# A change to a kernel

A Trainium2 kernel in raw Bass. Each change is traced through the code before it is run; then its result is given, and at the end why.

## The inputs

From the reference program:

~~~python
kernel_name = 'mk_gnn_resnorm_d4_gnn_r64_59b76c'
~~~

The reference program's inputs, by name, type and shape:

~~~text
x: float32 [10000, 512]
src: int32 [5000]
dst: int32 [5000]
L0_gnn_W1: float32 [512, 512]
L0_gnn_b1: float32 [512]
L0_gnn_W2: float32 [512, 512]
L0_gnn_b2: float32 [512]
L1_gnn_W_l: float32 [512, 512]
L1_gnn_b_l: float32 [512]
L1_gnn_W_r: float32 [512, 512]
L1_gnn_gamma: float32 [512]
L1_gnn_beta: float32 [512]
L2_gnn_W1: float32 [512, 1024]
L2_gnn_a_src1: float32 [4, 256]
L2_gnn_a_dst1: float32 [4, 256]
L2_gnn_b1: float32 [1024]
L2_gnn_W2: float32 [1024, 1024]
L2_gnn_a_src2: float32 [4, 256]
L2_gnn_a_dst2: float32 [4, 256]
L2_gnn_b2: float32 [1024]
L2_gnn_Wfc: float32 [1024, 512]
L2_gnn_bfc: float32 [512]
L3_gnn_W: float32 [512, 512]
L3_gnn_b: float32 [512]
L3_gnn_gamma: float32 [512]
L3_gnn_beta: float32 [512]
~~~

## The kernel

This version passes the check below. Parts that the changes do not touch are left out, as marked.

~~~python
from contextlib import ExitStack
import concourse.bass as bass
from concourse import mybir
F32 = mybir.dt.float32
F16 = mybir.dt.float16
I32 = mybir.dt.int32
ALU = mybir.AluOpType
ACT = mybir.ActivationFunctionType
AX = mybir.AxisListType
ds = bass.ds
P = 128
D = 512
HC = 1024
HEADS = 4
C = HC // HEADS
S = 4
# ... lines 17 to 22 left out
W_SCALE = 256.0
# ... lines 24 to 27 left out
CARRY_IN = (0, 96)
CARRY_OUT = (96, 0)
W_GIN1, W_GIN2, W_SAGE_L, W_SAGE_R, W_GAT1, W_GAT2, W_FC, W_GCN = 0, 1, 2, 3, 4, 6, 10, 12
UNITS = 13
# ... lines 32 to 37 stand in the diff
        self.edges = edges
        self.groups = -(-nodes // (2 * GROUP)) * 2
        self.padded = self.groups * GROUP
        self.sent = self.padded - 1
        self.edge_cols = -(-(edges + 1) // P)
        self.edge_rows = self.edge_cols * P
        self.tiles = -(-edges // (4 * EDGES)) * 4
# ... lines 45 to 48 left out
class Signal:
    def __init__(self, sem, base):
        self.sem, self.base = sem, base
    def at(self, n):
        return self.base + n
class Signals:
    def __init__(self, nc, ctx):
        self.nc, self.ctx, self.sems, self.total, self.raised = nc, ctx, {}, {}, []
    def take(self, name, total, software=False):
        if name not in self.sems:
            self.sems[name] = self.ctx.enter_context(self.nc.semaphore(name))
            self.total[name] = 0 if software else 1
            if not software:
                self.raised.append(self.sems[name])
        s = Signal(self.sems[name], self.total[name])
        self.total[name] += total
        return s
    def raise_all(self, eng, which):
        for sem in self.raised[which::5]:
            eng.sem_inc(sem, 1)
    def pair(self, name, total, software=False):
        return [self.take(f"{name}{u}", total, software) for u in range(2)]
    def four(self, name, total, software=False):
        return [self.take(f"{name}{v}", total, software) for v in range(4)]
class Steps:
    def __init__(self, sig):
        self.sig, self.first, self.n = sig, 0, 0
    def begin(self, first):
        self.first, self.n = first, 0
    def mark(self, ins):
        ins.then_inc(self.sig.sem, 1)
        self.n += 1
        return self.sig.at(self.first + self.n)
def settle(eng, kn):
    eng.sem_inc(kn.passed, 1)
# ... lines 84 to 90 left out
def following(i, u):
    return i + u, 1 - u
def in_quads(eng, n, body):
    if n > 4:
        with eng.Fori(0, n // 4 - 1) as i:
            for v in range(4):
                body(i, v, 4)
    for v in range(4):
        body(n // 4 - 1, v, 3 - v)
def after(i, v, by):
    return i + (v + by) // 4, (v + by) % 4
def in_two(i, v):
    return i * 2 + v // 2, v % 2
class Kernel:
    def __init__(self, nc, ctx, dims, dram):
        self.nc, self.ctx, self.d, self.dram = nc, ctx, dims, dram
        self.sig = Signals(nc, ctx)
        self.stages = []
# ... lines 109 to 112 left out
        def sb(name, shape, dt):
            return ctx.enter_context(nc.sbuf_tensor(name, shape, dt))
        self.ident = sb("ident", [P, P], F32)
        self.ones = sb("ones", [P, P], F32)
        self.w_hi = sb("w_hi", [P, UNITS, 4 * D], F16)
        self.w_lo = sb("w_lo", [P, UNITS, 4 * D], F16)
        self.wa_hi = sb("wa_hi", [P, 12, 2 * HEADS], F16)
# ... lines 120 to 124 left out
        self.same = sb("same", [P, d.tiles * P], F16)
        self.dst_f = sb("dst_f", [P, d.tiles], F32)
        self.src_i = sb("src_i", [P, d.tiles], I32)
        self.dst_i = sb("dst_i", [P, d.tiles], I32)
        self.final_i = sb("final_i", [P, d.tiles], I32)
        self.count = sb("count", [P, d.tiles], F32)
        self.mean_scale = sb("mean_scale", [P, d.tiles], F32)
        self.dinv = sb("dinv_sb", [P, d.tiles], F32)
        self.src_dinv = sb("src_dinv", [P, d.tiles], F32)
        self.bn_scale = sb("bn_scale", [P, 4], F32)
        self.bn_shift = sb("bn_shift", [P, 4], F32)
        self.bn_stats = sb("bn_stats", [P, 4, 2 * 6 * (d.groups // 2)], F32)
        self.minus_half = sb("minus_half", [P, d.tiles], F32)
        self.eps = sb("eps", [P, S], F32)
        self.bank = [ctx.enter_context(nc.psum_tensor(f"bank{n}", [P, D], F32)) for n in range(8)]
    def weights(self, lo, unit, k, n, width):
        w = self.w_lo if lo else self.w_hi
        per = 4 * D // width
        at = (k % per) * width + n * D
        return w[:, unit + k // per, at:at + D]
    def buffer(self, mem, name, shape, dt):
        self.buffers += 1
        return mem.enter_context(self.nc.sbuf_tensor(f"{name}_{self.buffers}", shape, dt))
    def add(self, stage):
        self.stages.append(stage)
    def run(self):
        nc = self.nc
        meet = self.meet
# ... lines 153 to 160 stand in the diff
                if which in stage:
                    stage[which](eng)
                eng.drain().then_inc(meet, 1)
                eng.wait_ge(meet, 5 * (n + 2))
# ... lines 165 to 179 left out
def split_product(pe, out, stationary, moving, chunks):
    for k in range(chunks):
        s_hi, s_lo = stationary(k)
        m_hi, m_lo = moving(k)
        last = k == chunks - 1
        pe.matmul(out, s_lo, m_hi, start=(k == 0), stop=False)
# ... lines 186 to 260 stand in the diff
        g = nc.gpsimd
        g.memset(blank[:, 0:HC], 0.0)
        a = st.mark(g.memset(kn.ones[:], 1.0))
        st.mark(g.memset(kn.ident[:], 0.0))
        g.memset(kn.eps[:], EPS)
# ... lines 266 to 286 stand in the diff
            pool.indirect_dma_start(dram["sorted"], bass.IndirectOffsetOnAxis(ap=place[:, j:j + 1], axis=0),
                                    pairs[:, j, :], None)\
                .then_inc((sorted_first[j] if j < 2 else sorted_out).sem, 16)
        pool.wait_ge(sorted_out.sem, sorted_out.at(16 * (J - 1)))
# ... lines 291 to 358 stand in the diff
    mem = ExitStack()
    def sb(name, shape, dt):
        return kn.buffer(mem, name, shape, dt)
# ... lines 362 to 364 left out
    spread = [sb(f"spread{u}", [P, P], F32) for u in range(2)]
    same_f = [sb(f"same_f{u}", [P, P], F32) for u in range(2)]
    one = [sb(f"one{u}", [P, 1], F32) for u in range(2)]
# ... lines 368 to 373 stand in the diff
    row_done = kn.sig.pair("row_done", T // 2)
    same_done = kn.sig.pair("same_done", T // 2)
    same_f_done = kn.sig.pair("same_f_done", T // 2)
    count_done = kn.sig.pair("count_done", T // 2)
    carried = kn.sig.pair("carried", T // 2)
    counts = take("counts", T)
    ends = take("ends", 6)
    def rows(first, partitions, step, n):
        base = dram["sorted"]
        return bass.AP(base.tensor, base.offset + 2 * first, [[2, partitions], [2 * step, n], [1, 4]])
    def sync(sp):
        sp.dma_start(rec[1:96], rows(1, 95, EDGES, T)).then_inc(rec_in.sem, 16)
        sp.dma_start(rec[97:128], rows(96, 31, EDGES, T)).then_inc(rec_in.sem, 16)
        for u in range(2):
            for p, first in ((CARRY_IN[u], u * EDGES), (CARRY_OUT[u], (u + 1) * EDGES)):
                sp.dma_start(rec[p:p + 1, u:T:2, :], rows(first, 1, 2 * EDGES, T // 2)).then_inc(rec_in.sem, 16)
    def vector(dve):
        v = nc.vector
        dve.wait_ge(rec_in.sem, rec_in.at(16 * 6))
        v.tensor_copy(kn.dst_f[:], rec[:, :, 1]).then_inc(cols.sem, 1)
# ... lines 394 to 397 left out
        v.tensor_tensor(equal_next[:], kn.dst_f[:], next_f[:], ALU.is_equal).then_inc(cols.sem, 1)
        dve.wait_ge(cols.sem, cols.at(5))
        v.scalar_tensor_tensor(out=kn.final_i[:], in0=equal_next[:], scalar=float(FAR), in1=kn.dst_f[:],
                               op0=ALU.mult, op1=ALU.add).then_inc(cols.sem, 1)
        dve.wait_ge(cols.sem, cols.at(6))
        for u in range(2):
            v.memset(kn.final_i[CARRY_IN[u]:CARRY_IN[u] + 1, u:T:2], FAR).then_inc(cols.sem, 1)
        for u in range(2):
# ... lines 406 to 424 stand in the diff
        v.tensor_scalar(kn.dinv[:], kn.count[:], 1.0, None, ALU.add).then_inc(ends.sem, 1)
        dve.wait_ge(ends.sem, ends.at(1))
        v.reciprocal(kn.mean_scale[:], tmp[:]).then_inc(ends.sem, 1)
    def gpsimd(pool):
# ... lines 429 to 440 stand in the diff
def edge_sum_stage(kn, rows_dram, in_scale, out_scale):
    nc, d, dram, take, pair, four = kn.nc, kn.d, kn.dram, kn.sig.take, kn.sig.pair, kn.sig.four
    T, H, Q = d.tiles, d.tiles // 2, d.tiles // 4
    AHEAD = 3
    mem = ExitStack()
    def several(n, name, shape, dt):
        return [kn.buffer(mem, f"{name}{u}", shape, dt) for u in range(n)]
    rows = several(4, "e_rows", [P, D], F32)
    gather_at = several(4, "e_gather_at", [P, 1], I32)
    lhs = several(2, "e_lhs", [P, P], F32)
    out = several(2, "e_out", [P, D], F32)
    final_at = several(2, "e_final_at", [P, 1], I32)
    total = [kn.bank[u] for u in range(2)]
# ... lines 454 to 456 left out
    lhs_ready = pair("lhs_ready", H)
    carried = pair("carried", H)
    summed = pair("summed", H)
    evacuated = pair("evacuated", H)
    start = take("start", 1)
    def gpsimd(pool):
        g = nc.gpsimd
        def gather(i, v, n):
            j, u = in_two(i, v)
            if not (isinstance(i, int) and i == 0):
                pool.wait_ge(summed[u].sem, summed[u].at(j - 1))
            g.tensor_copy(gather_at[v][:], kn.src_i[:, ds(i * 4 + v, 1)]).then_inc(indexed.sem, 1)
# ... lines 469 to 474 left out
        def tile(i, v, left):
            t = i * 4 + v
            j, u = in_two(i, v)
            n = t + 1 + AHEAD + t if left >= AHEAD else T + t
            if left >= AHEAD:
                gather(*after(i, v, AHEAD), n)
            pool.wait_ge(scattered[u].sem, scattered[u].at(j * 16))
            g.tensor_copy(final_at[u][:], kn.final_i[:, ds(t, 1)]).then_inc(indexed.sem, 1)
            pool.wait_ge(indexed.sem, indexed.at(n + 1))
            pool.wait_ge(evacuated[u].sem, evacuated[u].at(j + 1))
            settle(pool, kn)
            pool.indirect_dma_start(dram["sum"], bass.IndirectOffsetOnAxis(ap=final_at[u][:], axis=0),
                                    out[u][:], None, bounds_check=d.nodes - 1, oob_is_err=False)\
                .then_inc(scattered[u].sem, 16)
        for v in range(AHEAD):
            gather(0, v, v + 1)
        in_quads(pool, T, tile)
# ... lines 492 to 523 stand in the diff
            j, u = in_two(i, v)
            pe.wait_ge(lhs_ready[u].sem, lhs_ready[u].at(j + 1))
            pe.wait_ge(carried[u].sem, carried[u].at(j + 1))
            pe.wait_ge(evacuated[u].sem, evacuated[u].at(j))
            pe.matmul(total[u][:], lhs[u][:], rows[v][:], start=True, stop=True).then_inc(summed[u].sem, 1)
        in_quads(pe, T, tile)
    mem.close()
    return {"gpsimd": gpsimd, "vector": vector, "scalar": scalar, "tensor": tensor}
def degree_stage(kn):
    nc, d, dram, take = kn.nc, kn.d, kn.dram, kn.sig.take
    T = d.tiles
    dinv_out = take("dinv_out", 16 * T, software=True)
    dinv_in = take("dinv_in", 16 * T, software=True)
    fixed = take("fixed", 2)
    def gpsimd(pool):
        for t in range(T):
            pool.indirect_dma_start(dram["dinv"], bass.IndirectOffsetOnAxis(ap=kn.final_i[:, t:t + 1], axis=0),
                                    kn.dinv[:, t:t + 1], None, bounds_check=d.nodes - 1, oob_is_err=False)\
                .then_inc(dinv_out.sem, 16)
        pool.wait_ge(dinv_out.sem, dinv_out.at(16 * T))
        for t in range(T):
            pool.indirect_dma_start(kn.src_dinv[:, t:t + 1], None, dram["dinv"],
                                    bass.IndirectOffsetOnAxis(ap=kn.src_i[:, t:t + 1], axis=0),
                                    bounds_check=d.padded - 1, oob_is_err=False).then_inc(dinv_in.sem, 16)
        pool.wait_ge(dinv_in.sem, dinv_in.at(16 * T))
        for u in range(2):
            nc.gpsimd.memset(kn.src_dinv[CARRY_IN[u]:CARRY_IN[u] + 1, u:T:2], 1.0).then_inc(fixed.sem, 1)
        pool.wait_ge(fixed.sem, fixed.at(2))
    return {"gpsimd": gpsimd}
def edge_attention_stage(kn, rows_dram, logits_dram):
    nc, d, dram, take, pair, four = kn.nc, kn.d, kn.dram, kn.sig.take, kn.sig.pair, kn.sig.four
    T, H, Q = d.tiles, d.tiles // 2, d.tiles // 4
    AHEAD = 3
    mem = ExitStack()
# ... lines 558 to 561 left out
    K = HEADS
# ... lines 563 to 568 left out
    spread = two("a_spread", [P, K, P], F32)
# ... lines 570 to 574 left out
    lhs = two("a_lhs", [P, K, P], F32)
# ... lines 576 to 580 left out
    total = [[kn.bank[2 * u], kn.bank[2 * u + 1]] for u in range(2)]
    row_ps = [kn.bank[4 + u][:].rearrange("p (h q) -> p h q", h=K) for u in range(2)]
# ... lines 583 to 592 left out
    row_done = pair("row_done", H)
    shift_ready = pair("shift_ready", H)
    weighed = pair("weighed", H)
    lhs_ready = pair("lhs_ready", H)
    den_done = pair("den_done", H)
    summed = pair("summed", H)
# ... lines 599 to 602 left out
    def gpsimd(pool):
        g = nc.gpsimd
        def gather(i, v, n):
            t = i * 4 + v
            j, u = in_two(i, v)
            if not (isinstance(i, int) and i == 0):
                pool.wait_ge(summed[u].sem, summed[u].at(j - 1))
            g.tensor_copy(gather_at[v][:], kn.src_i[:, ds(t, 1)]).then_inc(indexed.sem, 1)
            g.tensor_copy(dst_at[v][:], kn.dst_i[:, ds(t, 1)]).then_inc(indexed.sem, 1)
# ... lines 612 to 620 left out
        def tile(i, v, left):
            t = i * 4 + v
            j, u = in_two(i, v)
            n = (t + 1 + AHEAD) * 2 + t if left >= AHEAD else 2 * T + t
            if left >= AHEAD:
                gather(*after(i, v, AHEAD), n)
            pool.wait_ge(scattered[u].sem, scattered[u].at(j * 16))
            g.tensor_copy(final_at[u][:], kn.final_i[:, ds(t, 1)]).then_inc(indexed.sem, 1)
            pool.wait_ge(indexed.sem, indexed.at(n + 1))
            pool.wait_ge(evacuated[u].sem, evacuated[u].at(j + 1))
            settle(pool, kn)
            pool.indirect_dma_start(dram["sum_gat"], bass.IndirectOffsetOnAxis(ap=final_at[u][:], axis=0),
                                    out[u][:], None, bounds_check=d.nodes - 1, oob_is_err=False)\
                .then_inc(scattered[u].sem, 16)
# ... lines 635 to 639 left out
    def vector(dve):
        v = nc.vector
        v.memset(total[1][0][0:1, :], 0.0).then_inc(start.sem, 1)
# ... lines 643 to 714 left out
    def scalar(act):
# ... lines 716 to 721 left out
        def tile(i, v, left):
# ... lines 723 to 733 left out
            for h in range(K):
                ins = act.activation(out[u][:, h * C:(h + 1) * C],
                                     total[u][h // 2][:, (h % 2) * C:(h % 2 + 1) * C], ACT.Copy,
                                     scale=rden[u][:, h:h + 1])
# ... lines 738 to 768 left out
        self.kn, self.nc, n = kn, kn.nc, kn.d.groups
# ... lines 770 to 793 left out
def gin_stage(kn):
    nc, d, dram, take, pair = kn.nc, kn.d, kn.dram, kn.sig.take, kn.sig.pair
    G, H = d.groups, d.groups // 2
    mem = ExitStack()
# ... lines 798 to 815 left out
    hi_done = take("hi_done", 4 * G)
    lo_done = take("lo_done", 4 * G)
# ... lines 818 to 821 left out
    prod = take("prod", S * G)
# ... lines 823 to 825 left out
    def sync(sp):
        def load(i, u):
            sp.wait_ge(rows_out[u].sem, rows_out[u].at(i * S))
            sp.dma_start(x[u][:], node_rows(dram["x"], i, u)).then_inc(x_in[u].sem, 16)
            sp.wait_ge(stored[u].sem, stored[u].at(i * 16))
            sp.dma_start(z[u][:], node_rows(dram["sum"], i, u)).then_inc(sum_in[u].sem, 16)
        def group(i, u, last):
            if not last:
                load(*following(i, u))
            sp.wait_ge(rows_out[u].sem, rows_out[u].at(i * S + S))
            sp.dma_start(node_rows(dram["x1"], i, u), z[u][:]).then_inc(stored[u].sem, 16)
        load(0, 0)
        in_pairs(sp, G, group)
        for u in range(2):
            sp.wait_ge(stored[u].sem, stored[u].at(16 * H))
    def gpsimd(pool):
        def group(i, u, last):
            pool.wait_ge(z_ready[u].sem, z_ready[u].at(i * S + S))
            nc.gpsimd.tensor_tensor(x[u][:], x[u][:], kn.gin_b2[:].unsqueeze(1).broadcast_to([P, S, D]), ALU.add)\
                .then_inc(x_ready[u].sem, 1)
            norm.pool(pool, i * 2 + u)
        in_pairs(pool, G, group)
# ... lines 848 to 880 left out
    def scalar(act):
# ... lines 882 to 886 left out
        def group(i, u, last):
            g = i * 2 + u
            for m in range(4):
# ... lines 890 to 893 left out
                act.activation(r_f[m % 2][:], mm[m][:], ACT.Relu, scale=GIN_UNSCALE * GIN_SCALE,
                               bias=kn.vec_scaled[:, V_GIN_B1 + m:V_GIN_B1 + m + 1]).then_inc(r_done.sem, 1)
# ... lines 896 to 934 left out
def linear_stage(kn, layer):
    nc, d, dram, take, pair = kn.nc, kn.d, kn.dram, kn.sig.take, kn.sig.pair
    G, H = d.groups, d.groups // 2
    sage = layer == "sage"
    chunks = 8 if sage else 4
    unit = W_SAGE_L if sage else W_GCN
    bias = V_SAGE_B if sage else V_GCN_B
    x_dram = dram["x1"] if sage else dram["x3"]
    mem = ExitStack()
# ... lines 944 to 958 left out
    hi_done = take("hi_done", chunks * G)
    lo_done = take("lo_done", chunks * G)
# ... lines 961 to 968 left out
            sp.dma_start(z[u][:], node_rows(dram["sum"], i, u)).then_inc(sum_in[u].sem, 16)
# ... lines 970 to 1072 left out
    nc, take = kn.nc, kn.sig.take
    mem = ExitStack()
# ... lines 1075 to 1078 left out
    def vector(dve):
        v = nc.vector
        for m in range(4):
            v.bn_aggr(mv[:, m, :], kn.bn_stats[:, m, :]).then_inc(steps.sem, 1)
        dve.wait_ge(steps.sem, steps.at(6))
        v.tensor_tensor(kn.bn_scale[:], rstd[:], kn.vec[:, gamma:gamma + 4], ALU.mult).then_inc(steps.sem, 1)
        dve.wait_ge(steps.sem, steps.at(7))
        v.tensor_tensor(neg[:], mv[:, :, 0], kn.bn_scale[:], ALU.mult).then_inc(steps.sem, 1)
        dve.wait_ge(steps.sem, steps.at(8))
        v.tensor_tensor(kn.bn_shift[:], kn.vec[:, beta:beta + 4], neg[:], ALU.subtract).then_inc(steps.sem, 1)
    def gpsimd(pool):
        g = nc.gpsimd
        pool.wait_ge(steps.sem, steps.at(4))
        g.tensor_scalar(rstd[:], mv[:, :, 1], EPS, None, ALU.add).then_inc(steps.sem, 1)
        pool.wait_ge(steps.sem, steps.at(5))
        g.tensor_tensor(rstd[:], rstd[:], kn.minus_half[:, 0:1].broadcast_to([P, 4]), ALU.pow).then_inc(steps.sem, 1)
    mem.close()
    return {"vector": vector, "gpsimd": gpsimd}
def batch_norm_stage(kn, layer):
    nc, d, dram, take, pair = kn.nc, kn.d, kn.dram, kn.sig.take, kn.sig.pair
    G, H = d.groups, d.groups // 2
    sage = layer == "sage"
    func = ACT.Relu if sage else ACT.Gelu
    x_dram, out_dram = (dram["x1"], dram["x2"]) if sage else (dram["x3"], dram["out"])
    K = HEADS
    mem = ExitStack()
# ... lines 1105 to 1113 left out
        wide = two("b_wide", [P, HC], F32)
# ... lines 1115 to 1128 left out
    hi_done = take("hi_done", 4 * G if sage else 0)
    lo_done = take("lo_done", 4 * G if sage else 0)
    prod = take("prod", 2 * S * G if sage else 0)
# ... lines 1132 to 1166 left out
    def gpsimd(pool):
        in_pairs(pool, G, lambda i, u, last: norm.pool(pool, i * 2 + u))
# ... lines 1169 to 1214 left out
    def scalar(act):
        def apply(i, u):
            act.wait_ge(h_in[u].sem, h_in[u].at(i * 16 + 16))
            for m in range(4):
                act.activation(h[u][:, m, :], h[u][:, m, :], func, scale=kn.bn_scale[:, m:m + 1],
                               bias=kn.bn_shift[:, m:m + 1]).then_inc(f_done[u].sem, 1)
# ... lines 1221 to 1297 left out
def gat_stage(kn, layer):
    nc, d, dram, take, pair = kn.nc, kn.d, kn.dram, kn.sig.take, kn.sig.pair
    G, H = d.groups, d.groups // 2
    first = layer == 1
    K = HEADS
    CH = HC // P
    bias = V_GAT1_B if first else V_GAT2_B
# ... lines 1305 to 1307 left out
    mem = ExitStack()
# ... lines 1309 to 1315 left out
    if first:
        wide = two("t_wide", [P, HC], F32)
# ... lines 1318 to 1331 left out
    prod = take("prod", products * G)
# ... lines 1333 to 1344 left out
    def ahead(i):
        return not (isinstance(i, int) and i == H - 1)
# ... lines 1347 to 1406 left out
    def vector(dve):
        v = nc.vector
        def combine(i, u):
            dve.wait_ge(sum_in[u].sem, sum_in[u].at(i * 16 + 16))
            for s in range(S):
                w = h_in[s % 2]
                dve.wait_ge(w.sem, w.at(i * 64 + u * 32 + (s // 2) * 16 + 16))
                for h in range(K):
                    cols = slice(h * C, (h + 1) * C)
                    ins = v.scalar_tensor_tensor(out=z[u][:, s, cols], in0=hrow[s % 2][:, cols],
# ... lines 1417 to 1419 left out
        def group(i, u, last):
# ... lines 1421 to 1423 left out
            if first:
                dve.wait_ge(al_stored[u].sem, al_stored[u].at(i * 16))
                for s in range(S):
                    dve.wait_ge(al_prod.sem, al_prod.at(g * S + s + 1))
                    v.tensor_scalar(al[u][:, s, :], al_ps, UNSCALE, None, ALU.mult).then_inc(al_done.sem, 1)
                return
            dve.wait_ge(x_ready.sem, x_ready.at(g + 1))
            for s in range(S):
                dve.wait_ge(prod.sem, prod.at(g * S + s + 1))
                v.scalar_tensor_tensor(out=x[:, s, :], in0=mm[s][:], scalar=UNSCALE, in1=x[:, s, :],
                                       op0=ALU.mult, op1=ALU.add).then_inc(y_done.sem, 1)
# ... lines 1435 to 1440 left out
    def scalar(act):
        def parts(i, u, chunks):
            g = i * 2 + u
            for k in chunks:
                act.wait_ge(turned[u].sem, turned[u].at(i * CH + k + 1))
                act.wait_ge(r_lo_done.sem, r_lo_done.at(g * CH + (k - 1 if k >= 2 else 0)))
                act.activation(r_f[k % 2][:], tp[k % 2][:], ACT.Relu, scale=A_SCALE,
                               bias=kn.vec_scaled[:, bias + k:bias + k + 1]).then_inc(r_done.sem, 1)
                act.wait_ge(r_done.sem, r_done.at(g * CH + k + 1))
                act.copy(r_hi[:, u, k, :], r_f[k % 2][:]).then_inc(r_hi_done.sem, 1)
        def group(i, u, last):
            g = i * 2 + u
            for n in range(products):
                if first:
                    s, half = divmod(n, 2)
                    w = wide_stored[s % 2]
                    act.wait_ge(w.sem, w.at(g * 32 + (s // 2) * 16))
                    act.wait_ge(prod.sem, prod.at(g * products + n + 1))
# ... lines 1459 to 1464 left out
    def tensor(pe):
# ... lines 1466 to 1473 left out
        def group(i, u, last):
            g = i * 2 + u
            pe.wait_ge(r_lo_done.sem, r_lo_done.at(g * CH + CH))
            for n in range(products):
                s, half = divmod(n, 2) if first else (n, 0)
                split = lambda k: (r_hi[:, u, k, s * P:(s + 1) * P], r_lo[:, u, k, s * P:(s + 1) * P])
                unit, width = (W_GAT2, HC) if first else (W_FC, D)
# ... lines 1481 to 1484 left out
                split_product(pe, mm[half if first else s][:], split,
                              lambda k: (kn.weights(False, unit, k, half, width),
                                         kn.weights(True, unit, k, half, width)), CH).then_inc(prod.sem, 1)
# ... lines 1488 to 1498 left out
def graph_layers_kernel(nc, nodes, edges, io):
    d = Dims(nodes, edges)
    dram = dict(io)
    def scratch(name, shape, dt=F32):
        dram[name] = nc.dram_tensor(name, shape, dt, kind="Internal").ap()
# ... lines 1504 to 1509 left out
    for name in ("h1", "h2"):
        scratch(name, (d.padded, HC))
    for name in ("al1", "al2"):
        scratch(name, (d.padded, 2 * HEADS))
    scratch("h", (4, P, d.padded))
    with ExitStack() as ctx:
# ... lines 1516 to 1526 stand in the diff
        kn.add(gat_stage(kn, 1))
        kn.add(edge_attention_stage(kn, dram["h2"], dram["al2"]))
        kn.add(gat_stage(kn, 2))
        kn.add(edge_sum_stage(kn, dram["x3"], kn.src_dinv, ones))
# ... lines 1531 to 1534 left out
def lay_out(inputs, d):
# ... lines 1536 to 1542 left out
    def unit(w):
        k, n = w.shape
        per = 4 * D // n
        return w.reshape(k // P // per, per, P, n).transpose(0, 2, 1, 3).reshape(-1, P, 4 * D)
    weights = [np.asarray(inputs["L0_gnn_W1"]), np.asarray(inputs["L0_gnn_W2"]),
# ... lines 1548 to 1553 left out
    attention = np.stack([np.stack([np.asarray(inputs[f"L2_gnn_a_src{n}"]).reshape(-1),
# ... lines 1555 to 1581 left out
~~~

## The check

Each version is built for the chip and then run in the instruction-level simulator with its race detector on. The run must end, and the outputs must be finite and agree with the reference within bounds. A version can fail by a data race, a semaphore race, a deadlock, NaN or inf, wrong values, a read of memory that it has not written, or a refusal by the build. The simulator fills memory that was never written with NaN and refuses most reads of bytes that still belong to an earlier tile. The race detector takes semaphore waits and drains, with what follows from them, as order. Queue order serves between TensorE's matmuls and transposes, except in the row-tile case below; on another engine it does not order a compute instruction's write after an earlier compute instruction's read, whatever the distance. It also counts as data races, when nothing orders them, two engines on one PSUM bank and 32-partition quadrant, reads included; two matmuls from different row tiles of one tiling mode into one bank and quadrant; and two Pool instructions in which different Q7 cores both read or both write the same 16 partitions, the cores being counted from each operand's start partition. A wait on an engine's compute instruction covers its earlier compute instructions. Most reads of SBUF or PSUM bytes last written under another tensor's name are refused, padding included.

## Change 1, to the kernel above

~~~diff
--- before.py
+++ after.py
@@ -32,6 +32,7 @@
 V_GIN_B1, V_SAGE_B, V_SAGE_G, V_SAGE_BETA, V_GAT1_B, V_GAT2_B, V_GCN_B, V_GCN_G, V_GCN_BETA = (
     0, 4, 8, 12, 16, 24, 32, 36, 40)
 VECTORS = 44
+ENGINES = ("sync", "gpsimd", "scalar", "vector", "tensor")
 class Dims:
     def __init__(self, nodes, edges):
         self.nodes = nodes
@@ -153,8 +154,7 @@
         block = self.ctx.enter_context(nc.Block())
         stages = self.stages
         def program(eng, which):
-            names = ("sync", "gpsimd", "scalar", "vector", "tensor")
-            self.sig.raise_all(eng, names.index(which))
+            self.sig.raise_all(eng, ENGINES.index(which))
             eng.drain().then_inc(meet, 1)
             eng.wait_ge(meet, 5)
             for n, stage in enumerate(stages):
@@ -186,75 +186,68 @@
         pe.matmul(out, s_hi, m_lo, start=False, stop=False)
         mm = pe.matmul(out, s_hi, m_hi, start=False, stop=last)
     return mm
+def together(*stages):
+    def programs(which):
+        def run(eng):
+            for stage in stages:
+                if which in stage:
+                    stage[which](eng)
+        return run
+    return {which: programs(which) for which in ENGINES}
 def setup_stage(kn):
     nc, d, dram, take = kn.nc, kn.d, kn.dram, kn.sig.take
     J = d.edge_cols
+    JV = -(-J * 3 // 7)
     mem = ExitStack()
     def sb(name, shape, dt):
         return kn.buffer(mem, name, shape, dt)
     blank = sb("blank", [P, HC + HEADS], F32)
     dst_row = sb("dst_row", [P, J * P], I32)
     key_row = sb("key_row", [P, J * P], F32)
-    junk = dst_row[:, 0:J * P // 2].bitcast(F16)
+    junk = [dst_row[:, u * (J * P // 2):(u + 1) * (J * P // 2)].bitcast(F16) for u in range(2)]
     pairs = sb("pairs", [P, J, 2], I32)
     key_col = sb("key_col", [P, J], F32)
+    key_half = sb("key_half", [P, J], F32)
     j_col = sb("j_col", [P, J], F32)
     before = sb("before", [P, P], F32)
     junk2 = sb("junk2", [P, P], F16)
     less = sb("less", [P, J], F32)
     tied = sb("tied", [P, J], F32)
+    signs = sb("signs", [P, J], F32)
     place = sb("place", [P, J], I32)
-    stage_w = [sb(f"stage_w{u}", [P, 4 * D], F32) for u in range(2)]
-    a_rows = sb("a_rows", [P, 2, HC], F32)
-    prod = sb("prod", [P, HC], F32)
-    wa = sb("wa", [P, 12, 2 * HEADS], F32)
     sentinel = sb("sentinel", [1, 2], I32)
     small_in = take("small_in", 16 * 3)
     dst_in = take("dst_in", 16)
     pairs_in = take("pairs_in", 16)
-    a_in = [take(f"a_in{n}", 16) for n in range(2)]
-    zeroed = take("zeroed", 16 * (2 * d.groups + 1))
     blank_ready = take("blank_ready", 1)
+    zeroed = take("zeroed", 16 * (d.groups + 1))
+    kn.wide_zeroed = take("wide_zeroed", 16 * d.groups)
     pool_steps = Steps(take("pool_steps", 10))
-    w_in = [take("w_in0", 16 * 7), take("w_in1", 16 * 6)]
-    w_hi_done = take("w_hi_done", UNITS)
-    w_done = take("w_done", UNITS)
-    wa_read = take("wa_read", 6 * 2 * 2 + 1)
-    wa_steps = take("wa_steps", 12 * 4 + 2)
-    order = take("order", 2 * J + 6)
+    order = take("order", JV + J + 7)
+    sign_steps = take("sign_steps", J - JV)
     vec_done = take("vec_done", 2)
     sorted_out = take("sorted_out", 16 * (J - 1), software=True)
     sorted_first = kn.sig.pair("scattered", 16, software=True)
-    gat_units = list(range(W_GAT1, W_FC))
     def sync(sp):
         sp.dma_start(dst_row[:], dram["dst"].partition_broadcast(P)).then_inc(dst_in.sem, 16)
         sp.dma_start(pairs[:], dram["edges"]).then_inc(pairs_in.sem, 16)
         sp.dma_start(kn.vec[:], dram["vectors"]).then_inc(small_in.sem, 16)
         sp.dma_start(kn.gin_b2[:], dram["gin_b2"].partition_broadcast(P)).then_inc(small_in.sem, 16)
         sp.dma_start(kn.fc_b[:], dram["fc_b"].partition_broadcast(P)).then_inc(small_in.sem, 16)
-        for n in range(2):
-            if n == 1:
-                sp.wait_ge(wa_read.sem, wa_read.at(4 * 2))
-            sp.dma_start(a_rows[:], dram["attention"][n].partition_broadcast(P)).then_inc(a_in[n].sem, 16)
-            for unit in (range(0, 6) if n == 0 else range(6, UNITS)):
-                if unit >= 2:
-                    sp.wait_ge(w_done.sem, w_done.at(unit - 1))
-                    done = sum(2 * 2 for g in gat_units if g <= unit - 2)
-                    if done:
-                        sp.wait_ge(wa_read.sem, wa_read.at(done))
-                sp.dma_start(stage_w[unit % 2][:], dram["weights"][unit]).then_inc(w_in[unit % 2].sem, 16)
         sp.wait_ge(blank_ready.sem, blank_ready.at(1))
         rows = d.padded // P
         per = rows // d.groups
         wide = dram["sum_gat"].rearrange("(p r) c -> p r c", r=rows)
         thin = dram["sum"].rearrange("(p r) c -> p r c", r=rows)
         for g in range(d.groups):
-            sp.dma_start(wide[:, g * per:(g + 1) * per, :],
-                         blank[:].unsqueeze(1).broadcast_to([P, per, HC + HEADS])).then_inc(zeroed.sem, 16)
             sp.dma_start(thin[:, g * per:(g + 1) * per, :],
                          blank[:, 0:D].unsqueeze(1).broadcast_to([P, per, D])).then_inc(zeroed.sem, 16)
         sp.dma_start(dram["dinv"].rearrange("(p r) c -> p (r c)", p=P), kn.ones[:, 0:rows]).then_inc(zeroed.sem, 16)
-        sp.wait_ge(zeroed.sem, zeroed.at(16 * (2 * d.groups + 1)))
+        for g in range(d.groups):
+            sp.dma_start(wide[:, g * per:(g + 1) * per, :],
+                         blank[:].unsqueeze(1).broadcast_to([P, per, HC + HEADS])).then_inc(kn.wide_zeroed.sem, 16)
+        sp.wait_ge(zeroed.sem, zeroed.at(16 * (d.groups + 1)))
+        sp.wait_ge(kn.wide_zeroed.sem, kn.wide_zeroed.at(16 * d.groups))
     def gpsimd(pool):
         st = pool_steps
         st.begin(0)
@@ -266,21 +259,21 @@
         b = st.mark(g.memset(kn.minus_half[:], -0.5))
         pool.wait_ge(st.sig.sem, a)
         g.memset(blank[:, HC:], 1.0).then_inc(blank_ready.sem, 1)
-        pool.wait_ge(st.sig.sem, b)
-        st.mark(g.affine_select(out=kn.ident[:], in_=kn.ident[:], compare_op=ALU.not_equal, fill=1.0,
-                                base=0, pattern=[[-1, P]], channel_multiplier=1))
-        st.mark(g.affine_select(out=before[:], in_=kn.ones[:], compare_op=ALU.is_gt, fill=0.0,
-                                base=0, pattern=[[-1, P]], channel_multiplier=1))
         st.mark(g.iota(key_row[:].rearrange("p (j q) -> p j q", q=P), [[1, J], [0, P]], base=0,
                        channel_multiplier=0, allow_small_or_imprecise_dtypes=True))
         st.mark(g.iota(j_col[:], [[1, J]], base=0, channel_multiplier=0,
                        allow_small_or_imprecise_dtypes=True))
+        st.mark(g.affine_select(out=before[:], in_=kn.ones[:], compare_op=ALU.is_gt, fill=0.0,
+                                base=0, pattern=[[-1, P]], channel_multiplier=1))
+        pool.wait_ge(st.sig.sem, b)
+        st.mark(g.affine_select(out=kn.ident[:], in_=kn.ident[:], compare_op=ALU.not_equal, fill=1.0,
+                                base=0, pattern=[[-1, P]], channel_multiplier=1))
         st.mark(g.memset(sentinel[:, 0:1], 0))
         st.mark(g.memset(sentinel[:, 1:2], d.sent))
         n = st.mark(g.memset(kn.src_dinv[:], 1.0))
         pool.wait_ge(st.sig.sem, n)
         pool.dma_start(dram["sorted"][0:1, :], sentinel[:]).then_inc(sorted_out.sem, 16)
-        pool.wait_ge(order.sem, order.at(2 * J + 6))
+        pool.wait_ge(order.sem, order.at(JV + J + 7))
         pool.wait_ge(small_in.sem, small_in.at(48))
         pool.wait_ge(pairs_in.sem, pairs_in.at(16))
         for j in range(J):
@@ -291,68 +284,129 @@
         for first in sorted_first:
             pool.wait_ge(first.sem, first.at(16))
     def scalar(act):
-        for unit in range(UNITS):
-            act.wait_ge(w_in[unit % 2].sem, w_in[unit % 2].at(16 * (unit // 2 + 1)))
-            act.activation(kn.w_hi[:, unit, :], stage_w[unit % 2][:], ACT.Copy, scale=W_SCALE)\
-               .then_inc(w_hi_done.sem, 1)
+        act.wait_ge(order.sem, order.at(3))
+        with act.Fori(0, J - JV) as j:
+            act.wait_ge(sign_steps.sem, sign_steps.at(j))
+            act.activation(junk[1], key_row[:], ACT.Sign, scale=-1.0, bias=key_half[:, ds(j + JV, 1)],
+                           accum_out=signs[:, ds(j + JV, 1)]).then_inc(sign_steps.sem, 1)
         act.wait_ge(small_in.sem, small_in.at(48))
         act.mul(kn.vec_scaled[:, 0:V_GIN_B1 + 4], kn.vec[:, 0:V_GIN_B1 + 4], GIN_SCALE).then_inc(vec_done.sem, 1)
         act.mul(kn.vec_scaled[:, V_GIN_B1 + 4:], kn.vec[:, V_GIN_B1 + 4:], A_SCALE).then_inc(vec_done.sem, 1)
     def vector(dve):
         v = nc.vector
-        dve.wait_ge(pool_steps.sig.sem, pool_steps.sig.at(10))
+        dve.wait_ge(pool_steps.sig.sem, pool_steps.sig.at(6))
         dve.wait_ge(dst_in.sem, dst_in.at(16))
         dve.wait_ge(pairs_in.sem, pairs_in.at(16))
-        dve.wait_ge(small_in.sem, small_in.at(48))
         v.scalar_tensor_tensor(out=key_row[:], in0=dst_row[:], scalar=float(J), in1=key_row[:],
                                op0=ALU.mult, op1=ALU.add).then_inc(order.sem, 1)
         v.scalar_tensor_tensor(out=key_col[:], in0=pairs[:, :, 1], scalar=float(J), in1=j_col[:],
                                op0=ALU.mult, op1=ALU.add).then_inc(order.sem, 1)
-        with dve.Fori(0, J) as j:
-            dve.wait_ge(order.sem, order.at(j * 2 + 2))
-            v.tensor_scalar(junk, key_row[:], key_col[:, ds(j, 1)], None, ALU.is_lt, ALU.add,
-                            accum_out=less[:, ds(j, 1)]).then_inc(order.sem, 1)
+        dve.wait_ge(order.sem, order.at(2))
+        v.tensor_scalar(key_half[:], key_col[:], -0.5, None, ALU.add).then_inc(order.sem, 1)
+        def ties(j):
             v.scalar_tensor_tensor(out=junk2[:], in0=key_row[:, ds(j * P, P)], scalar=key_col[:, ds(j, 1)],
                                    in1=before[:], op0=ALU.is_equal, op1=ALU.mult,
                                    accum_out=tied[:, ds(j, 1)]).then_inc(order.sem, 1)
-        dve.wait_ge(order.sem, order.at(2 * J + 2))
+        with dve.Fori(0, JV) as j:
+            dve.wait_ge(order.sem, order.at(j * 2 + 3))
+            v.tensor_scalar(junk[0], key_row[:], key_col[:, ds(j, 1)], None, ALU.is_lt, ALU.add,
+                            accum_out=less[:, ds(j, 1)]).then_inc(order.sem, 1)
+            ties(j)
+        with dve.Fori(0, J - JV) as j:
+            dve.wait_ge(order.sem, order.at(j + 2 * JV + 3))
+            ties(j + JV)
+        dve.wait_ge(sign_steps.sem, sign_steps.at(J - JV))
+        dve.wait_ge(order.sem, order.at(JV + J + 3))
+        v.tensor_scalar(less[:, JV:], signs[:, JV:], float(J * P), 0.5, ALU.add, ALU.mult).then_inc(order.sem, 1)
+        dve.wait_ge(order.sem, order.at(JV + J + 4))
         v.tensor_tensor(less[:], less[:], tied[:], ALU.add).then_inc(order.sem, 1)
-        dve.wait_ge(order.sem, order.at(2 * J + 3))
-        v.tensor_scalar(less[:], less[:], 1.0, None, ALU.add).then_inc(order.sem, 1)
-        dve.wait_ge(order.sem, order.at(2 * J + 4))
-        v.tensor_copy(place[:], less[:]).then_inc(order.sem, 2)
-        n = 0
-        for unit in range(UNITS):
-            dve.wait_ge(w_in[unit % 2].sem, w_in[unit % 2].at(16 * (unit // 2 + 1)))
-            dve.wait_ge(w_hi_done.sem, w_hi_done.at(unit + 1))
-            v.scalar_tensor_tensor(out=kn.w_lo[:, unit, :], in0=stage_w[unit % 2][:], scalar=W_SCALE,
+        dve.wait_ge(order.sem, order.at(JV + J + 5))
+        v.tensor_scalar(place[:], less[:], 1.0, None, ALU.add).then_inc(order.sem, 2)
+        v.memset(kn.bn_stats[:], 0.0)
+    mem.close()
+    return {"sync": sync, "gpsimd": gpsimd, "scalar": scalar, "vector": vector}
+def plain_weights(kn):
+    nc, dram, take = kn.nc, kn.dram, kn.sig.take
+    units = [n for n in range(UNITS) if not W_GAT1 <= n < W_FC]
+    mem = ExitStack()
+    stage_w = [kn.buffer(mem, f"p_stage{u}", [P, 4 * D], F32) for u in range(2)]
+    w_in = [take("w_in0", 16 * 4), take("w_in1", 16 * 3)]
+    scaled = take("w_scaled", len(units))
+    hi_done = take("w_hi_done", len(units))
+    lo_done = take("w_lo_done", len(units))
+    def sync(sp):
+        for n, unit in enumerate(units):
+            if n >= 2:
+                sp.wait_ge(lo_done.sem, lo_done.at(n - 1))
+            sp.dma_start(stage_w[n % 2][:], dram["weights"][unit]).then_inc(w_in[n % 2].sem, 16)
+    def scalar(act):
+        for n, unit in enumerate(units):
+            w = stage_w[n % 2]
+            act.wait_ge(w_in[n % 2].sem, w_in[n % 2].at(16 * (n // 2 + 1)))
+            act.mul(w[:], w[:], W_SCALE).then_inc(scaled.sem, 1)
+            act.wait_ge(scaled.sem, scaled.at(n + 1))
+            act.copy(kn.w_hi[:, unit, :], w[:]).then_inc(hi_done.sem, 1)
+    def gpsimd(pool):
+        for n, unit in enumerate(units):
+            pool.wait_ge(hi_done.sem, hi_done.at(n + 1))
+            nc.gpsimd.tensor_tensor(kn.w_lo[:, unit, :], stage_w[n % 2][:], kn.w_hi[:, unit, :], ALU.subtract)\
+                .then_inc(lo_done.sem, 1)
+    mem.close()
+    return {"sync": sync, "scalar": scalar, "gpsimd": gpsimd}
+def attention_weights(kn):
+    nc, dram, take = kn.nc, kn.dram, kn.sig.take
+    units = list(range(W_GAT1, W_FC))
+    mem = ExitStack()
+    stage_w = [kn.buffer(mem, f"f_stage{u}", [P, 4 * D], F32) for u in range(2)]
+    a_rows = kn.buffer(mem, "a_rows", [P, 2, HC], F32)
+    prod = kn.buffer(mem, "f_prod", [P, HC], F32)
+    wa = kn.buffer(mem, "f_wa", [P, 12, 2 * HEADS], F32)
+    a_in = [take(f"a_in{n}", 16) for n in range(2)]
+    w_in = [take(f"w_in{n}", 16 * 3) for n in range(2)]
+    w_hi_done = take("w_hi_done", len(units))
+    w_done = take("w_lo_done", len(units))
+    wa_read = take("wa_read", 4 * len(units))
+    wa_done = take("wa_done", 4 * len(units) + 2)
+    def sync(sp):
+        sp.dma_start(a_rows[:], dram["attention"][0].partition_broadcast(P)).then_inc(a_in[0].sem, 16)
+        for n, unit in enumerate(units):
+            if n >= 2:
+                sp.wait_ge(w_done.sem, w_done.at(n - 1))
+                sp.wait_ge(wa_read.sem, wa_read.at(4 * (n - 1)))
+            if unit == W_GAT2:
+                sp.wait_ge(wa_read.sem, wa_read.at(4 * n))
+                sp.dma_start(a_rows[:], dram["attention"][1].partition_broadcast(P)).then_inc(a_in[1].sem, 16)
+            sp.dma_start(stage_w[n % 2][:], dram["weights"][unit]).then_inc(w_in[n % 2].sem, 16)
+    def vector(dve):
+        v = nc.vector
+        done = 0
+        for n, unit in enumerate(units):
+            layer = 0 if unit < W_GAT2 else 1
+            dve.wait_ge(w_in[n % 2].sem, w_in[n % 2].at(16 * (n // 2 + 1)))
+            v.tensor_scalar(kn.w_hi[:, unit, :], stage_w[n % 2][:], W_SCALE, None, ALU.mult)\
+                .then_inc(w_hi_done.sem, 1)
+            dve.wait_ge(w_hi_done.sem, w_hi_done.at(n + 1))
+            v.scalar_tensor_tensor(out=kn.w_lo[:, unit, :], in0=stage_w[n % 2][:], scalar=W_SCALE,
                                    in1=kn.w_hi[:, unit, :], op0=ALU.mult, op1=ALU.subtract)\
                 .then_inc(w_done.sem, 1)
-            if unit not in gat_units:
-                continue
-            layer = 0 if unit < W_GAT2 else 1
             dve.wait_ge(a_in[layer].sem, a_in[layer].at(16))
             for half in range(2):
-                k = 2 * (unit - W_GAT1) + half
-                w = stage_w[unit % 2][:, half * HC:(half + 1) * HC]
+                w = stage_w[n % 2][:, half * HC:(half + 1) * HC]
                 for side in range(2):
-                    if n:
-                        dve.wait_ge(wa_steps.sem, wa_steps.at(n))
+                    dve.wait_ge(wa_done.sem, wa_done.at(done))
                     v.tensor_tensor(prod[:], w, a_rows[:, side, :], ALU.mult).then_inc(wa_read.sem, 1)
-                    n_read = 4 * (unit - W_GAT1) + 2 * half + side + 1
-                    dve.wait_ge(wa_read.sem, wa_read.at(n_read))
-                    v.tensor_reduce(wa[:, k, side * HEADS:(side + 1) * HEADS],
+                    done += 1
+                    dve.wait_ge(wa_read.sem, wa_read.at(done))
+                    v.tensor_reduce(wa[:, 2 * n + half, side * HEADS:(side + 1) * HEADS],
                                     prod[:].rearrange("p (h c) -> p h c", h=HEADS), AX.X, ALU.add)\
-                        .then_inc(wa_steps.sem, 2)
-                    n += 2
-        dve.wait_ge(wa_steps.sem, wa_steps.at(n))
-        v.tensor_scalar(kn.wa_hi[:], wa[:], W_SCALE, None, ALU.mult).then_inc(wa_steps.sem, 1)
-        dve.wait_ge(wa_steps.sem, wa_steps.at(n + 1))
+                        .then_inc(wa_done.sem, 1)
+        dve.wait_ge(wa_done.sem, wa_done.at(done))
+        v.tensor_scalar(kn.wa_hi[:], wa[:], W_SCALE, None, ALU.mult).then_inc(wa_done.sem, 1)
+        dve.wait_ge(wa_done.sem, wa_done.at(done + 1))
         v.scalar_tensor_tensor(out=kn.wa_lo[:], in0=wa[:], scalar=W_SCALE, in1=kn.wa_hi[:],
-                               op0=ALU.mult, op1=ALU.subtract).then_inc(wa_steps.sem, 1)
-        v.memset(kn.bn_stats[:], 0.0).then_inc(wa_read.sem, 1)
+                               op0=ALU.mult, op1=ALU.subtract).then_inc(wa_done.sem, 1)
     mem.close()
-    return {"sync": sync, "gpsimd": gpsimd, "scalar": scalar, "vector": vector}
+    return {"sync": sync, "vector": vector}
 def tiles_stage(kn):
     nc, d, dram, take = kn.nc, kn.d, kn.dram, kn.sig.take
     T = d.tiles
@@ -368,6 +422,8 @@
     tmp = sb("tmp", [P, T], F32)
     row_ps = [kn.bank[u][:, 0:P] for u in range(2)]
     count_ps = [kn.bank[2 + u][:, 0:1] for u in range(2)]
+    def ahead(i):
+        return not (isinstance(i, int) and i == T // 2 - 1)
     rec_in = take("rec_in", 16 * 6)
     cols = take("cols", 9)
     spread_done = kn.sig.pair("spread_done", T // 2)
@@ -406,19 +462,28 @@
             ins = v.memset(one[u][:], 1.0)
         ins.then_inc(cols.sem, 1)
         dve.wait_ge(cols.sem, cols.at(9))
-        def tile(i, u, last):
+        def spread_out(i, u):
+            v.tensor_scalar(spread[u][:], kn.ones[:], kn.dst_f[:, ds(i * 2 + u, 1)], None, ALU.mult)\
+                .then_inc(spread_done[u].sem, 1)
+        def compare(i, u):
             t = i * 2 + u
-            c = CARRY_OUT[u]
-            v.tensor_scalar(spread[u][:], kn.ones[:], kn.dst_f[:, ds(t, 1)], None, ALU.mult)\
-                .then_inc(spread_done[u].sem, 1)
             dve.wait_ge(row_done[u].sem, row_done[u].at(i + 1))
             v.tensor_scalar(same_f[u][:], row_ps[u], kn.dst_f[:, ds(t, 1)], None, ALU.is_equal)\
                 .then_inc(same_f_done[u].sem, 1)
             v.tensor_scalar(kn.same[:, ds(t * P, P)], row_ps[u], kn.dst_f[:, ds(t, 1)], None, ALU.is_equal)\
                 .then_inc(same_done[u].sem, 1)
+        def tile(i, u, last):
+            c = CARRY_OUT[u]
+            if not last:
+                compare(*following(i, u))
+            if ahead(i):
+                spread_out(i + 1, u)
             dve.wait_ge(count_done[u].sem, count_done[u].at(i + 1))
-            v.tensor_copy(kn.count[:, ds(t, 1)], count_ps[u]).then_inc(counts.sem, 1)
             v.tensor_copy(one[1 - u][c:c + 1, :], count_ps[u][c:c + 1, :]).then_inc(carried[u].sem, 1)
+            v.tensor_copy(kn.count[:, ds(i * 2 + u, 1)], count_ps[u]).then_inc(counts.sem, 1)
+        spread_out(0, 0)
+        spread_out(0, 1)
+        compare(0, 0)
         in_pairs(dve, T, tile)
         dve.wait_ge(counts.sem, counts.at(T))
         v.tensor_scalar(tmp[:], kn.count[:], 1.0, None, ALU.max).then_inc(ends.sem, 1)
@@ -429,12 +494,19 @@
         pool.wait_ge(ends.sem, ends.at(3))
         nc.gpsimd.tensor_tensor(kn.dinv[:], kn.dinv[:], kn.minus_half[:], ALU.pow).then_inc(ends.sem, 3)
     def tensor(pe):
+        def row(i, u):
+            pe.wait_ge(spread_done[u].sem, spread_done[u].at(i + 1))
+            pe.wait_ge(same_done[u].sem, same_done[u].at(i))
+            pe.matmul(row_ps[u], spread[u][:], kn.ident[:], start=True, stop=True).then_inc(row_done[u].sem, 1)
         def tile(i, u, last):
-            pe.wait_ge(spread_done[u].sem, spread_done[u].at(i + 1))
-            pe.matmul(row_ps[u], spread[u][:], kn.ident[:], start=True, stop=True).then_inc(row_done[u].sem, 1)
             pe.wait_ge(same_f_done[u].sem, same_f_done[u].at(i + 1))
             pe.wait_ge(carried[1 - u].sem, carried[1 - u].at(i + u))
+            pe.wait_ge(counts.sem, counts.at(i * 2))
             pe.matmul(count_ps[u], same_f[u][:], one[u][:], start=True, stop=True).then_inc(count_done[u].sem, 1)
+            if ahead(i):
+                row(i + 1, u)
+        row(0, 0)
+        row(0, 1)
         in_pairs(pe, T, tile)
     mem.close()
     return {"sync": sync, "vector": vector, "tensor": tensor, "gpsimd": gpsimd}
@@ -492,32 +564,28 @@
         for u in range(2):
             pool.wait_ge(scattered[u].sem, scattered[u].at(16 * H))
     def vector(dve):
-        v_ = nc.vector
-        v_.memset(total[1][0:1, :], 0.0).then_inc(start.sem, 1)
-        def tile(i, v, left):
+        nc.vector.memset(total[1][0:1, :], 0.0).then_inc(start.sem, 1)
+    def scalar(act):
+        act.wait_ge(start.sem, start.at(1))
+        def matrix_and_carry(i, v):
             t = i * 4 + v
             j, u = in_two(i, v)
-            dve.wait_ge(summed[u].sem, summed[u].at(j))
-            v_.tensor_scalar(lhs[u][:], kn.same[:, ds(t * P, P)], in_scale[:, ds(t, 1)], None, ALU.mult)\
-              .then_inc(lhs_ready[u].sem, 1)
-        in_quads(dve, T, tile)
-    def scalar(act):
-        act.wait_ge(start.sem, start.at(1))
-        def carry(i, v):
-            j, u = in_two(i, v)
             c = CARRY_IN[u]
+            act.wait_ge(summed[u].sem, summed[u].at(j))
+            act.activation(lhs[u][:], kn.same[:, ds(t * P, P)], ACT.Copy, scale=in_scale[:, ds(t, 1)])\
+               .then_inc(lhs_ready[u].sem, 1)
             act.wait_ge(gathered[v].sem, gathered[v].at(i * 16 + 16))
             act.wait_ge(summed[1 - u].sem, summed[1 - u].at(j + u))
             act.copy(rows[v][c:c + 1, :], total[1 - u][c:c + 1, :]).then_inc(carried[u].sem, 1)
         def tile(i, v, left):
             j, u = in_two(i, v)
             if left:
-                carry(*after(i, v, 1))
+                matrix_and_carry(*after(i, v, 1))
             act.wait_ge(summed[u].sem, summed[u].at(j + 1))
             act.wait_ge(scattered[u].sem, scattered[u].at(j * 16))
             act.activation(out[u][:], total[u][:], ACT.Copy, scale=out_scale[:, ds(i * 4 + v, 1)])\
                .then_inc(evacuated[u].sem, 1)
-        carry(0, 0)
+        matrix_and_carry(0, 0)
         in_quads(act, T, tile)
     def tensor(pe):
         def tile(i, v, left):
@@ -1516,11 +1584,11 @@
         kn = Kernel(nc, ctx, d, dram)
         ones = kn.ones
         kn.add(setup_stage(kn))
-        kn.add(tiles_stage(kn))
-        kn.add(edge_sum_stage(kn, dram["x"], ones, ones))
+        kn.add(together(plain_weights(kn), tiles_stage(kn)))
+        kn.add(together(edge_sum_stage(kn, dram["x"], ones, ones), attention_weights(kn)))
         kn.add(gin_stage(kn))
         kn.add(edge_sum_stage(kn, dram["x1"], ones, kn.mean_scale))
-        kn.add({**linear_stage(kn, "sage"), **degree_stage(kn)})
+        kn.add(together(linear_stage(kn, "sage"), degree_stage(kn)))
         kn.add(norm_coefficients_stage(kn, V_SAGE_G, V_SAGE_BETA))
         kn.add(batch_norm_stage(kn, "sage"))
         kn.add(edge_attention_stage(kn, dram["h1"], dram["al1"]))
~~~

### Trace

1. Hunks in order.
 - `ENGINES` becomes a global and `raise_all` indexes it.
 - New `together` runs several stages' programs back to back on each engine.
 - `setup_stage` loses the weight work, splits `junk` in two, and adds `key_half`, `signs` and `sign_steps`. It re-counts `order` (JV + J + 7), reorders the Pool steps, and splits `zeroed` into `zeroed` and `kn.wide_zeroed`.
 - New `plain_weights` has two `p_stage` buffers and runs on sync, scalar and gpsimd.
 - New `attention_weights` has `f_stage`, `a_rows`, `f_prod` and `f_wa`, and runs on sync and vector.
 - `tiles_stage` pipelines `spread_out`, `compare` and `row`. `edge_sum_stage` moves `lhs` from vector to scalar.
 - The stage list joins plain_weights with tiles, edge_sum with attention_weights, and linear with degree.

2. `order` in setup: key_row 1, key_col 2, key_half 3. The first loop adds 2·JV and waits `order.at(j * 2 + 3)`, which is 3 on trip 0 and 2JV+1 on the last. It ends at 2JV+3. The second loop starts by waiting for 2JV+3, adds J−JV, and ends at JV+J+3. The scaling of `less[:, JV:]` gives +4, the add +5, and `place` adds 2 for +7. Pool waits `order.at(JV + J + 7)`. The count is exact.

3. Is the Sign form right? Each element gives +1 where key_row < key_col − 0.5 and −1 elsewhere; keys are integers, so zero never occurs. The sum is 2·less − J·P, and `float(J * P), 0.5, ALU.add, ALU.mult` recovers less. `signs` columns JV..J−1 are all written by trips 0..J−JV−1, and DVE waits `sign_steps.at(J - JV)`. `junk[u]` takes J·P/2 int32 words, which are J·P fp16 elements. ScalarE overwrites dst_row's second half only after `order.at(3)`, later than key_row's read of it. This part is sound.

4. Pool marks: ones 1, ident 2, minus_half 3, key_row iota 4, j_col 5, `before` 6, ident select 7, sentinel 8 and 9, src_dinv 10. DVE's wait for 6 covers key_row, j_col and `before`. `before` reads ones after the wait on `a` (1); the ident select comes after `b` (3). The removed DVE wait on small_in guarded nothing DVE still reads here.

5. `tiles_stage` order. PE: row(0,0), row(0,1), then tile(0,0) waits same_f_done0 ≥ 1, which compare(0,0) supplies after row_done0 ≥ 1. DVE tile(0,0) does compare(0,1), spread_out(1,0), then waits count_done0 ≥ 1. PE's row(1,0) needs spread_done0 ≥ 2 and same_done0 ≥ 1, both already issued. Tile(1,0) waits counts ≥ 2, which DVE reaches after tile(0,1); that in turn needs row_done0 ≥ 2, given by row(1,0). There is no cycle. spread[0] is rewritten after row_done0 ≥ 1, and same_f[0] after count_done0 ≥ 1. On the last trip `ahead` stops row and spread_out when i is the integer T//2 − 1. The body of `in_pairs` is left out.

6. `edge_sum_stage` on scalar: matrix_and_carry(0,1) comes before the evacuation of tile 0, and waits gathered[1] ≥ 16 and summed[0] ≥ 1; PE produces that from lhs[0]. `lhs` overwrite waits `summed[u].at(j)`. An SBUF Copy with a `[P,1]` scale is a legal ScalarE operand set. No cycle here either.

7. Semaphore counts in the new stages: 13 − 6 = 7 plain units, four on w_in0 and three on w_in1, as taken; six attention units, three each. plain_weights within itself: reload n waits `lo_done.at(n - 1)`, which covers Pool's read for n−2. ScalarE scales in place, waits `scaled.at(n + 1)`, then copies. Alone, each stage is ordered.

8. Do the joined stages own separate SBUF? `plain_weights` does `stage_w = [kn.buffer(mem, f"p_stage{u}", [P, 4 * D], F32) for u in range(2)]` and ends with `mem.close()` before it returns. Python evaluates `together(plain_weights(kn), tiles_stage(kn))` argument by argument, so `tiles_stage` allocates after those 2 × 8192 bytes per partition have been given back. `buffer` enters an `nc.sbuf_tensor` context, and leaving that context deallocates the tensor. The tile buffers therefore begin at the same free address as p_stage0. Of the printed ones, spread and same_f are 512 bytes each per partition, and the neighbours (rec among them) hold a few words per tile. They fall inside the 16 KiB.

9. Does any wait separate the two? `together` only concatenates per engine; the `eng.drain()` and `meet` barrier stand after both. Sync's trips in plain_weights: n=0 and n=1 issue at once, n=6 waits lo_done ≥ 5, then issues the load into p_stage0 on w_in0. The very next instructions are `sp.dma_start(rec[1:96], ...)` and `rec[97:128]`, with no wait on w_in0, scaled or lo_done. At that moment unit n=6 is being loaded into p_stage0, and n=5 may still be under scaling in p_stage1. The Trainium skill, on DMA engines, states that two DMAs on one queue are not ordered in their writes and that only the completion semaphore orders them. So the rec loads and the p_stage0 load write the same bytes unordered.

10. The overlap continues. After rec_in reaches 96, DVE writes spread, same_f and one in that region, while ScalarE's `act.mul(w[:], w[:], W_SCALE)` and Pool's subtract for n=6 work on p_stage0. Nothing on DVE waits for lo_done. Could `CARRY` loads or `rec_in` help? The loads wait on nothing, and DVE's wait is on rec_in itself.

11. The same construction recurs: `together(edge_sum_stage(...), attention_weights(kn))`. edge_sum closes its `mem`, and f_stage0 then starts where e_rows0 did (4 × 2 KiB equals the 8 KiB of f_stage0). Pool's gathers into rows and sync's weight loads run from the stage's start on different queues with no common semaphore. linear with degree is harmless, since degree allocates no buffers.

12. Which symptom comes first? Rec's writes conflict with the n=6 load on any schedule, before any read of either. A later read by ScalarE of p_stage0 after rec has landed would be a read of another tensor's bytes, and wrong weights could follow, but both are consequences that depend on timing. Arithmetic, counts and waits inside each stage close. The forecast is a data race in SBUF between plain_weights' staging buffers and the tile stage's buffers. The remaining doubt is whether the allocator really hands the same bytes out again, which the code's closing of `mem` per stage implies.

Verdict before the run: it fails with a data race (chance of passing: 12 in 100).

### Result

The version failed with a data race.

~~~text
RaceCondition: Single-core race (core 0)
WRITE(rec_17) without proper synchronization with prior op WRITE(p_stage0_15) that updates w_in0 to 65, but this WRITE only waited on w_in0 >= 49. Both are SDMA packets (numbered per (queue, engine) ring, over the whole run, in the order their producers registered them): prior is packets on HWDGE queue of SP (qSPDynamicHW) engines 0,1,2,3,4,5,6,7,8,9,10,11,12,13,14,15 (#52 on engine 0); current is packets on HWDGE queue of SP (qSPDynamicHW) engines 0,1,2,3,4 (#53 on engine 0): the two DMAs spray these bytes over their engines differently (or the simulator does not know which engine moves which [cut]
Prior Instruction I-138 :  SP DMACopy wait:S[w_lo_done]>=6 out=[dt.float32@p_stage0_15_set:[[2048, 128], [1, 2048]]] in=[dt.float32@in_weights_set+3145728:[[2048, 128], [1, 2048]]] queue=qSPDynamicHW mode=Copy oob_is_err=True cce_op=AluOpType.bypass single_packet=False ant_dge_precooked=True  update:S[w_in0]+=16
Current Instruction I-139 :  SP DMACopy out=[dt.int32@rec_17_set+160:[[160, 95], [4, 40], [1, 4]]] in=[dt.int32@sorted_set+2:[[2, 95], [254, 40], [1, 4]]] queue=qSPDynamicHW mode=Copy oob_is_err=True cce_op=AluOpType.bypass single_packet=False ant_dge_precooked=True  update:S[rec_in]+=16
~~~

## Trying a fix

Step 8 found it and step 9 the missing wait: p_stage0_15 is released before tiles_stage allocates rec_17, so I-138 (w_in0 1 + 64 = 65) and I-139 (known only to 49) write the same bytes. Step 11's attention_weights pair has the same slip and is mended too.

~~~diff
--- before.py
+++ after.py
@@ -326,8 +326,7 @@
     mem.close()
     return {"sync": sync, "gpsimd": gpsimd, "scalar": scalar, "vector": vector}
-def plain_weights(kn):
+def plain_weights(kn, mem):
     nc, dram, take = kn.nc, kn.dram, kn.sig.take
     units = [n for n in range(UNITS) if not W_GAT1 <= n < W_FC]
-    mem = ExitStack()
     stage_w = [kn.buffer(mem, f"p_stage{u}", [P, 4 * D], F32) for u in range(2)]
     w_in = [take("w_in0", 16 * 4), take("w_in1", 16 * 3)]
@@ -352,10 +351,8 @@
             nc.gpsimd.tensor_tensor(kn.w_lo[:, unit, :], stage_w[n % 2][:], kn.w_hi[:, unit, :], ALU.subtract)\
                 .then_inc(lo_done.sem, 1)
-    mem.close()
     return {"sync": sync, "scalar": scalar, "gpsimd": gpsimd}
-def attention_weights(kn):
+def attention_weights(kn, mem):
     nc, dram, take = kn.nc, kn.dram, kn.sig.take
     units = list(range(W_GAT1, W_FC))
-    mem = ExitStack()
     stage_w = [kn.buffer(mem, f"f_stage{u}", [P, 4 * D], F32) for u in range(2)]
     a_rows = kn.buffer(mem, "a_rows", [P, 2, HC], F32)
@@ -406,5 +403,4 @@
         v.scalar_tensor_tensor(out=kn.wa_lo[:], in0=wa[:], scalar=W_SCALE, in1=kn.wa_hi[:],
                                op0=ALU.mult, op1=ALU.subtract).then_inc(wa_done.sem, 1)
-    mem.close()
     return {"sync": sync, "vector": vector}
 def tiles_stage(kn):
@@ -1585,6 +1581,10 @@
         ones = kn.ones
         kn.add(setup_stage(kn))
-        kn.add(together(plain_weights(kn), tiles_stage(kn)))
-        kn.add(together(edge_sum_stage(kn, dram["x"], ones, ones), attention_weights(kn)))
+        with ExitStack() as mem:
+            plain = plain_weights(kn, mem)
+            kn.add(together(plain, tiles_stage(kn)))
+        with ExitStack() as mem:
+            attention = attention_weights(kn, mem)
+            kn.add(together(edge_sum_stage(kn, dram["x"], ones, ones), attention))
         kn.add(gin_stage(kn))
         kn.add(edge_sum_stage(kn, dram["x1"], ones, kn.mean_scale))
~~~

Each outer stack keeps the weight buffers allocated until its partner has allocated and closed its own, so the joined stages own disjoint bytes. The second pair needs about 28 KiB plus at least 13 KiB per partition beside the permanent tensors, which likely fits. Building attention_weights first changes no semaphore base, since the printed names differ. What remains is a fault that the early stop hid, in the pipelined tile stage or the scalar edge work. Chance of passing: 85 in 100.

The patched version passed the check.

The run bears out the cause for the first pair and the forecast that the buffers fit. The patched version was not run on a chip. The patch cures the fault: it adds no wait, keeps both joins and their overlap, and gives up only the SBUF that the two partners shared. Its `attention_weights` half mends a pair that no run showed failing or tested alone, so the need for it rests on the code.

## Why change 1 failed

The deciding rule is on the Trainium skill's DMA page: the writes of two DMAs are not ordered by being on one engine and queue; a wait on the first one's completion semaphore before the second is issued orders them. A chip would be harmed too, because weights and records can overwrite each other. Before the change the weight staging sat in `setup_stage`, and the `meet` barrier at that stage's end separated it from `rec`.

The trace in hindsight. The forecast was right, and by the real cause: steps 8 and 9 decided it and hold. Step 9's "lo_done ≥ 5" counts from the base; with base 1 it is the message's 6. Step 12's doubt, whether the same bytes are handed out again, is settled by the message together with the pass of the patched version. Step 11's second pair, `f_stage` against `e_rows`, is the same construction, which the failing run did not reach; the patched version removes it through the second `with ExitStack() as mem`. Step 5 rested partly on the left-out body of `in_pairs`.

To carry over. When two stages are merged so that they run without the barrier that stood between them, check that each one's buffers are still allocated while the other's are taken, or that waits order their uses of the shared bytes. Freeing at build time is safe where a barrier or wait separates the users at run time, and the completion semaphore of each DMA among them has been waited for before it.
